# A change to a kernel

A Trainium2 kernel in Tile. Each change is traced through the code before it is run; then its result is given, and at the end why.

## The inputs

From the reference program:

~~~python
kernel_name = 'mk_gnn_ffn_d1_gnn_r8_6ff0ff'
~~~

The reference program's inputs, by name, type and shape:

~~~text
x: float32 [6250, 512]
src: int32 [100000]
dst: int32 [100000]
edge_attr_8: float32 [100000, 8]
L0_gnn_W: float32 [512, 512]
L0_gnn_b: float32 [512]
L0_gnn_w_att_src: float32 [8, 64]
L0_gnn_w_att_dst: float32 [8, 64]
L0_ffn_Wa: float32 [3, 160, 160]
L0_ffn_ba: float32 [3, 160]
L0_ffn_Ws: float32 [3, 160, 160]
L0_ffn_bs: float32 [3, 160]
~~~

## The kernel

This version passes the check below. Parts that the changes do not touch are left out, as marked.

~~~python
import math
import numpy as np
import concourse.bass as bass
import concourse.tile as tile
from concourse import mybir
from concourse.bass import ds
F32 = mybir.dt.float32
BF16 = mybir.dt.bfloat16
I32 = mybir.dt.int32
AF = mybir.ActivationFunctionType
ALU = mybir.AluOpType
AX = mybir.AxisListType
SP_ONLY = [mybir.EngineType.SP]
IN_RANGE = "edge endpoints are node numbers"
P = 128
D = 512
HEADS = 8
HD = 64
HW_ = HD + 1
ROW = HEADS * HW_
CPW = 3
WE = CPW * P
SPAN = 64
EPS = 1e-5
FAR = 99999
NEG = -1.0e30
MAGIC = 12582912.0
RANGE = 80.0
PB = 4
ACT_HEADS = 1
GBUFS = 4
# ... lines 32 to 35 left out
class Plan:
    def __init__(self, n, e):
        self.N, self.E = n, e
        self.NT = NT = -(-n // P)
        self.NP = NT * P
        self.NCH = -(-e // P)
        self.NW = -(-self.NCH // CPW)
        self.W0 = -(-self.NW // 2)
        self.NG = self.W0
# ... lines 45 to 48 left out
        self.TB = TB = min(int(node(self.W0)) // P, NT - 1)
        self.base = [0, TB * P]
        def group_of(t, s):
            w = math.sqrt(min((t + 1) * P, n) / n) * e / WE + 1.0
            return min(max(int(math.ceil(w)) - self.first[s], 0), self.NG - 1)
        self.ready = {}
        for t in range(NT):
            self.ready[t] = self.NG - 1 if t == TB else group_of(t, 0 if t < TB else 1)
        self.early = group_of(TB, 1)
        order = sorted(range(NT), key=lambda t: (self.ready[t], t == TB, t))
        sizes, k = [], NT
        for c in TAIL if NT > 2 * PB else []:
# ... lines 61 to 66 left out
        for c in sizes:
            self.batches.append(order[i : i + c])
# ... lines 69 to 71 left out
    def heads_after(self, g):
        return min(g + 1, self.NG - 1)
    def ring_windows(self, g):
        out = []
        for k in range(P):
            h = g - ((g - k // 2) % (P // 2))
            s = k % 2
            out.append(self.first[s] + h if 0 <= h < self.count[s] else -1)
        return out
def host_arrays(plan, x, src, dst, attr, W, b, wsrc, wdst, Wa, ba, Ws, bs):
    c = np.ascontiguousarray
    f = np.float32
    N, E, NT, NP, NCH, NW = plan.N, plan.E, plan.NT, plan.NP, plan.NCH, plan.NW
    A = {}
    xp = np.zeros((NP, D), f)
    xp[:N] = x
    A["x"] = xp
    xq = xp.reshape(P, NT, 4, P)
    A["xT"] = c(xq.transpose(1, 3, 2, 0)).reshape(NT, P, 4 * P)
    ep = NCH * P
    sp = np.zeros(ep, np.int32)
    sp[:E] = src
    dp = np.full(ep, FAR, np.int32)
    dp[:E] = dst
    dn = np.full(ep, FAR, np.int32)
    dn[: E - 1] = dst[1:]
    ap = np.zeros((ep, HEADS), f)
    ap[:E] = attr
    cho = []
    for g in range(plan.NG):
        for k in range(2):
            for q in range(CPW):
                ch = (plan.first[k] + g) * CPW + q
                cho.append(ch if g < plan.count[k] and ch < NCH else -1)
    cho = np.array(cho)
    good = cho >= 0
    NC = len(cho)
    def chunks(a, fill):
        o = np.full((NC,) + a.shape[1:], fill, a.dtype)
        o[good] = a[cho[good]]
        return o
    A["src_l"] = c(chunks(sp.reshape(NCH, P), 0).T)
    A["dst_l"] = c(chunks(dp.reshape(NCH, P), FAR).T)
    A["dnx_l"] = c(chunks(dn.reshape(NCH, P), FAR).T)
    A["attr_l"] = c(chunks(ap.reshape(NCH, P, HEADS), 0).transpose(1, 0, 2)).reshape(P, NC * HEADS)
    A["src_e"] = c(sp.reshape(NCH, P, 1))
    A["dst_e"] = c(dp.reshape(NCH, P, 1))
    A["attr_e"] = c(ap.reshape(NCH, P, HEADS))
    lo = np.zeros(NW + 1, np.int32)
    lo[:NW] = dp[0 : NW * WE : WE][:NW]
    lo[0] = 0
    lo[NW] = N - 1
    dw = np.full((NW, WE), FAR, np.int32)
    dw.reshape(-1)[:ep] = dp
    NWB = plan.NWB = -(-2 * plan.NG // P)
    dr = np.full((NWB * P, WE), FAR, np.int32)
    lc = np.zeros((NWB * P,), np.int32)
    LW = plan.LW = 4 * -(-(2 * plan.NG) // 4)
    lr = np.full((1, LW), N - 1, np.int32)
    ln = np.full((1, LW), N - 1, np.int32)
    for w in range(NW):
        g, k = plan.group(w)
        dr[2 * g + k] = dw[w]
        lc[2 * g + k] = lo[w]
        lr[0, 2 * g + k] = lo[w]
        ln[0, 2 * g + k] = lo[w + 1]
# ... lines 138 to 143 stand in the diff
        h = plan.heads_after(g)
        for k, w in enumerate(plan.ring_windows(h)):
            if w >= 0:
                lq[k, col] = lo[w]
        w = plan.first[s] + min(g + 1, plan.count[s])
        above.append((lo[w] if w < NW else FAR, (t + 1) * P))
        w = plan.first[s] + h - P // 2
        if w >= plan.first[s]:
            below.append((lo[w], t * P))
    for t in range(NT):
        if t == plan.TB:
            h = plan.heads_after(plan.ready[t])
            w = h - P // 2
            for k, w_ in enumerate(plan.ring_windows(h)):
                if w_ >= 0 and w_ < plan.W0:
                    lq[k, t] = lo[w_]
            if w >= 0:
                below.append((lo[w], t * P))
        else:
            tile_case(t, t, plan.ready[t], 0 if t < plan.TB else 1)
    tile_case(NT, plan.TB, plan.early, 1)
    above.append((lo[plan.W0], plan.TB * P))
    below.append((lo[plan.W0], (plan.TB + 1) * P))
    A["lo_q"] = lq
    nr = max(len(above), len(below))
    ready = np.zeros((1, 2, nr), np.int32)
    need = np.zeros((1, 2, nr), f)
    ready[0, 0], need[0, 0] = FAR, 0
    ready[0, 1], need[0, 1] = 0, FAR
    for k, l in enumerate((above, below)):
        for q, (a, b_) in enumerate(l):
            ready[0, k, q], need[0, k, q] = a, b_
    A["ready"] = ready.reshape(1, 2 * nr)
    A["need"] = need.reshape(1, 2 * nr)
    A["W"] = c(W)
    A["vec"] = c(np.stack([b, wsrc.reshape(-1), wdst.reshape(-1)]).reshape(1, 3 * D))
    feat_rows = [(0, 2), (1, 3)]
    l0 = np.zeros((P, 5 * P), f)
    l1 = np.zeros((P, 2 * P + 2 * 32 + 5 * P), f)
    l2 = np.zeros((P, 4 * 32 + P), f)
    b0 = np.zeros((P, 5), f)
    b1 = np.zeros((P, 5), f)
    b2 = np.zeros((P, 1), f)
    pick = np.zeros((P, 8), f)
    o = 0
    lcol = 2 * P + 64
    for k, (Wt, bt) in enumerate(((Wa, ba), (Ws, bs))):
        l1[:, k * P : (k + 1) * P] = Wt[1][:P, :P].T
        l1[:, 2 * P + 32 * k : 2 * P + 32 * (k + 1)] = Wt[1][P:, :P].T
        for p in range(2):
            q = 2 * k + p
            for col, row in ((0, feat_rows[p][0]), (1, feat_rows[p][1]), (35, 4), (36, 5)):
                l0[row, q * P : (q + 1) * P] = Wt[0][:P, col]
                l0[row, 4 * P + 32 * q : 4 * P + 32 * (q + 1)] = Wt[0][P:, col]
# ... lines 198 to 201 left out
            l1[32 * q : 32 * q + 32, lcol + q * P : lcol + (q + 1) * P] = Wt[1][:P, P:].T
            l1[32 * q : 32 * q + 32, lcol + 4 * P + 32 * q : lcol + 4 * P + 32 * (q + 1)] = Wt[1][P:, P:].T
            for r in ((100,), (100, 101))[p]:
                l2[:, 32 * q + r - 100] = Wt[2][r, :P]
                l2[32 * q : 32 * q + 32, 4 * 32 + 32 * q + r - 100] = Wt[2][r, P:]
                b2[32 * q + r - 100, 0] = bt[2][r]
                pick[32 * q + r - 100, 3 * k + (0 if p == 0 else r - 99)] = 1
    A["l0"], A["l1"], A["l2"], A["fb0"], A["fb1"], A["fb2"] = l0, l1, l2, b0, b1, b2
    K = np.zeros((P, 128 + 64 + 1 + 64 + 16 + 128 + 8), f)
    K[:, 0:128] = np.arange(128)
    K[:, 128:192] = (np.arange(64) + 1) % 64
    K[:, 192] = np.arange(128) % 64
    K[:, 193:257] = np.tile(16 - np.arange(16), 4)
    K[:, 257:273] = np.arange(16) + 1
    K[:, 273:401] = np.eye(128)
    K[:, 401:409] = pick
    A["const"] = K
    return A
def bc(ap, shape):
    return ap.to_broadcast(shape)
def rsqrt_steps(nc, pool, v, n, out):
    i = pool.tile([P, n], I32, name="rs_i")
    t = pool.tile([P, n], F32, name="rs_t")
    yield "V", 0.07
    nc.vector.tensor_scalar(i, v.bitcast(I32), 1, None, op0=ALU.logical_shift_right)
    yield "V", 0.07
    nc.vector.tensor_scalar(i, i, -1.0, float(0x5F3759DF), op0=ALU.mult, op1=ALU.add)
    y = i.bitcast(F32)
    for k in range(3):
        yield "V", 0.07
        nc.vector.tensor_tensor(out=t, in0=y, in1=y, op=ALU.mult)
        yield "V", 0.07
        nc.vector.scalar_tensor_tensor(t, t, -0.5, v, op0=ALU.mult, op1=ALU.mult)
        yield "V", 0.07
        nc.vector.scalar_tensor_tensor(out, t, 1.5, y, op0=ALU.add, op1=ALU.mult)
        y = out
def run_all(steps):
    for _ in steps:
        pass
class Filler:
    def __init__(self):
        self.waiting = {1: [], 2: []}
        self.active = {1: None, 2: None}
    def add(self, stage, make):
        self.waiting[stage].append(make)
    def idle(self):
        return not any(self.waiting.values()) and not any(self.active.values())
    def _advance(self, stage, t):
        a = self.active[stage]
        try:
            a[1] = next(a[0])
            a[2] = t
        except StopIteration as e:
            if DEBUG: print("stage", stage, "done at it", t / 6.25, "waiting", {k: len(v) for k, v in self.waiting.items()})
            self.active[stage] = None
            if e.value is not None:
                self.waiting[stage + 1].append(e.value)
    def pump(self):
        for engine in "VPAS":
            self.slot(engine, 0.0, 1e9, True)
    def slot(self, engine, t, budget, anyhow=False):
        used = 0.0
        for stage in (2, 1):
            while used < budget:
                if self.active[stage] is None:
                    behind = len(self.waiting[2]) + (self.active[2] is not None)
                    if not self.waiting[stage] or (stage == 1 and behind > 1):
                        break
                    self.active[stage] = [self.waiting[stage].pop(0)(), None, 0.0]
                    self._advance(stage, t)
                    if self.active[stage] is None:
                        continue
                steps, (eng, dur, *free), done = self.active[stage]
                if eng != engine or (done > t + used and not free and not anyhow):
                    break
# ... lines 277 to 283 stand in the diff
    PSUM = bass.MemoryType.PSUM
    dram = tc.alloc_tile_pool(name="dram", bufs=1, space=bass.MemoryType.DRAM)
    cp = tc.alloc_tile_pool(name="cp", bufs=1)
    T = dram.tile([NP, ROW], F32, name="T")
    EDM = dram.tile([2 * NP + SPAN, 48], BF16, name="EDM")
    AGG = [dram.tile([NP + P, ROW], F32, name="AGG0"), dram.tile([NP + P, ROW], F32, name="AGG1")]
    ks = cp.tile([P, 409], F32, name="ks")
    nc.sync.dma_start(ks, const)
    iota = ks[:, 0:128]
    cmap = ks[:, 128:192]
    pmod = ks[:, 192:193]
    c16 = ks[:, 193:257]
    i16 = ks[:, 257:273]
    ident = ks[:, 273:401]
# ... lines 298 to 315 stand in the diff
    q0 = cp.tile([P, 5], F32, name="q0")
# ... lines 317 to 436 stand in the diff
        nc.vector.tensor_reduce(out=mm[:, 8:16], in_=esv, axis=AX.X, op=ALU.min)
        nc.vector.tensor_scalar(mm[:, 8:16], mm[:, 8:16], -1.0, None, op0=ALU.mult)
        pm = nq.tile([P, D], F32, name="pq")
        nc.tensor.transpose(pm[:16, :P], mm, ident)
        mc = n1.tile([16, 1], F32, name="mc")
        nc.vector.tensor_reduce(out=mc, in_=pm[:16, :P], axis=AX.X, op=ALU.max)
        mcb = n1.tile([16, P], F32, name="mcb")
        nc.vector.tensor_scalar(mcb, ones[:16, :], mc, None, op0=ALU.mult)
# ... lines 445 to 466 stand in the diff
        stats = p1.tile([P, nt, 2], F32, name="st2")
        X2 = p1.tile([P, nt, 112], F32, name="X2")
        yield "V", 0.1
        nc.vector.tensor_scalar(rs, agv[:, :, :, HD], 1e-37, None, op0=ALU.max)
        yield "V", 0.27
        nc.vector.reciprocal(rs, rs)
        def scale(i):
            nc.vector.tensor_tensor(out=agv[:, i, :, 0:HD], in0=agv[:, i, :, 0:HD], in1=bc(rs[:, i, :, None], [P, HEADS, HD]), op=ALU.mult)
        def add(i):
            xv_ = xs[:, i, :].rearrange("p (h d) -> p h d", h=HEADS)
            nc.vector.tensor_tensor(out=xv_, in0=xv_, in1=agv[:, i, :, 0:HD], op=ALU.add)
        st = [None] * nt
        def stat(i):
            st[i] = p1.tile([P, 6], F32, name=f"bn{i}")
            nc.vector.bn_stats(st[i], xs[:, i, :])
        def aggr(i):
            nc.vector.bn_aggr(stats[:, i, :], st[i])
        stages = (scale, add, stat, aggr)
        for k in range(nt + 3):
            for q in (3, 2, 1, 0):
                if 0 <= k - q < nt:
                    yield "V", (0.07 if q == 3 else 0.6), FREE
                    stages[q](k - q)
        var = p1.tile([P, nt], F32, name="var2")
        rstd = p1.tile([P, nt], F32, name="rstd2")
        nmr = p1.tile([P, nt], F32, name="nmr")
        sc = p1.tile([P, nt], F32, name="sc")
        yield "V", 0.07
        nc.vector.tensor_scalar(var, stats[:, :, 1], EPS, None, op0=ALU.add)
        yield from rsqrt_steps(nc, p1, var, nt, rstd)
        yield "V", 0.07
        nc.vector.scalar_tensor_tensor(nmr, stats[:, :, 0], -1.0, rstd, op0=ALU.mult, op1=ALU.mult)
        yield "V", 0.07, FREE
        nc.vector.tensor_scalar(sc, rstd, 1.0, None, op0=ALU.add)
        for i in range(nt):
            yield ("A", 0.37, FREE) if i else ("A", 0.37)
            nc.scalar.activation(X2[:, i, 0:107], xs[:, i, 0:107], AF.Identity, bias=nmr[:, i : i + 1], scale=rstd[:, i : i + 1])
        for i in range(nt):
            yield "A", 0.71, FREE
            nc.scalar.activation(xs[:, i, :], xs[:, i, :], AF.Identity, bias=nmr[:, i : i + 1], scale=sc[:, i : i + 1])
        V = p1.tile([P, nt, 4, 16], F32, name="V")
        mx = p1.tile([P, nt, 4], F32, name="mx")
        ft = p1.tile([P, nt, 8], F32, name="ft")
        gk = p1.tile([P, nt, 3], F32, name="gk")
# ... lines 511 to 513 left out
        nc.vector.scalar_tensor_tensor(V.rearrange("p t a b -> p t (a b)"), X2[:, :, 16:80], 0.5, bc(c16[:, None, :], [P, nt, 64]),
                                       op0=ALU.is_gt, op1=ALU.mult)
        yield "V", 0.07, FREE
        nc.vector.tensor_scalar(gk, X2[:, :, 0:3], 0.5, None, op0=ALU.is_gt)
        yield "V", 0.34, FREE
        nc.vector.tensor_reduce(out=mx, in_=V, axis=AX.X, op=ALU.max)
        yield "V", 0.08, FREE
        nc.vector.tensor_tensor(out=mk, in0=gk[:, :, 1:3], in1=bc(gk[:, :, 0:1], [P, nt, 2]), op=ALU.mult)
        yield "V", 0.08, FREE
        nc.vector.tensor_scalar(ft[:, :, 0:4], mx, 0.0, 16.0, op0=ALU.is_gt, op1=ALU.mult)
        yield "V", 0.08, FREE
        nc.vector.tensor_tensor(out=ac, in0=mk[:, :, 1:2], in1=gk[:, :, 1:2], op=ALU.mult)
        yield "V", 0.08, FREE
        nc.vector.tensor_tensor(out=ft[:, :, 0:4], in0=ft[:, :, 0:4], in1=mx, op=ALU.subtract)
        yield "V", 0.08, FREE
        nc.vector.tensor_tensor(out=mk[:, :, 1:2], in0=mk[:, :, 1:2], in1=ac, op=ALU.subtract)
# ... lines 530 to 532 left out
        nc.vector.tensor_tensor(out=ac, in0=mk[:, :, 0:1], in1=mk[:, :, 1:2], op=ALU.add)
        yield "P", 0.21 * nt
        pf = pp.tile([P, D], F32, name="pf")
        for i in range(nt):
            nc.tensor.transpose(pf[:6, i * P : (i + 1) * P], ft[:, i, 0:6], ident)
        yield "A", 0.55
        nc.scalar.activation(F[:6, : nt * P], pf[:6, : nt * P], AF.Copy)
        return mk, ac
    def ffn(nt, p1, hp, pp, F, mk, ac, O, store):
# ... lines 542 to 546 left out
        def first(q):
            ps[q] = pp.tile([P, D], F32, name="pg")
            nc.tensor.matmul(ps[q][:, :n], w0[:, q * P : (q + 1) * P], F[:, :n], start=True, stop=True)
        def second(q):
            p_ = ps[q] = pp.tile([P, D], F32, name="pg")
            lcol = 2 * P + 64
            if q < 4:
                k = q // 2
                nc.tensor.matmul(p_[:, :n], w1[:, k * P : (k + 1) * P], H0[:, q, :], start=True, stop=False)
                nc.tensor.matmul(p_[:, :n], w1[:, lcol + q * P : lcol + (q + 1) * P], H0[:, 4, :], start=False, stop=True)
            else:
                nc.tensor.matmul(p_[:, :n], w1[:, lcol + 4 * P : lcol + 5 * P], H0[:, 4, :], start=True, stop=False, skip_group_check=True)
                for c in range(4):
                    k = c // 2
                    nc.tensor.matmul(p_[32 * c : 32 * c + 32, :n], w1[:, 2 * P + 32 * k : 2 * P + 32 * (k + 1)], H0[:, c, :],
                                     start=False, stop=True, tile_position=(0, 32 * c), skip_group_check=True)
        for mm, H, qb, cost in ((first, H0, q0, us), (second, H1, q1, 2 * us)):
            for pair in ((0, 1), (2, 3), (4,)):
# ... lines 565 to 567 left out
                for q in pair:
                    yield ("A", nt / 4 * 0.57, FREE) if q % 2 else ("A", nt / 4 * 0.57)
                    nc.scalar.activation(H[:, q, :], ps[q][:, :n], AF.Relu, bias=qb[:, q : q + 1])
        yield "P", 2 * us
        py = pp.tile([P, D], F32, name="pg")
        nc.tensor.matmul(py[:, :n], w2[:, P : 2 * P], H1[:, 4, :], start=True, stop=False, skip_group_check=True)
        for c in range(4):
            nc.tensor.matmul(py[32 * c : 32 * c + 32, :n], w2[:, 32 * c : 32 * c + 32], H1[:, c, :], start=False, stop=True,
                             tile_position=(0, 32 * c), skip_group_check=True)
        yt = p1.tile([P, n], F32, name="yt")
        yield "A", nt / 4 * 0.57
        nc.scalar.activation(yt, py[:, :n], AF.Identity, bias=q2)
        pz = pp.tile([P, D], F32, name="pg")
# ... lines 581 to 588 left out
        nc.vector.tensor_tensor(out=y, in0=pzv[:, :, 0:3], in1=bc(mk[:, :, 0:1], [P, nt, 3]), op=ALU.mult)
        yield "V", 0.08, FREE
        nc.vector.tensor_tensor(out=y2, in0=pzv[:, :, 3:6], in1=bc(mk[:, :, 1:2], [P, nt, 3]), op=ALU.mult)
        yield "V", 0.08
        nc.vector.tensor_tensor(out=y, in0=y, in1=y2, op=ALU.add)
# ... lines 594 to 596 left out
        nc.vector.scalar_tensor_tensor(y, y, 0.5, bc(ac, [P, nt, 3]), op0=ALU.is_gt, op1=ALU.mult)
        yield "V", 0.08, FREE
        nc.vector.tensor_scalar(y2, y2, MAGIC, None, op0=ALU.add)
        yield "V", 0.08, FREE
        nc.vector.tensor_tensor(out=O[:, :, 160:161], in0=O[:, :, 160:161], in1=y[:, :, 2:3], op=ALU.add)
        yield "V", 0.08, FREE
        nc.vector.tensor_scalar(y2, y2, MAGIC - 1.0, None, op0=ALU.subtract)
        yield "V", 0.08
        nc.vector.tensor_tensor(out=y2, in0=y2, in1=bc(ac, [P, nt, 3]), op=ALU.mult)
        yield "V", 0.2
        nc.vector.tensor_tensor(out=oh, in0=bc(y2[:, :, 0:2, None], [P, nt, 2, 16]), in1=bc(i16[:, None, None, :], [P, nt, 2, 16]), op=ALU.is_equal)
        yield "V", 0.2
        nc.vector.scalar_tensor_tensor(O[:, :, 128:160], oh.rearrange("p t a b -> p t (a b)"), 2.0, O[:, :, 128:160], op0=ALU.mult, op1=ALU.add)
        yield "S", 0.5
        store()
    with tc.tile_pool(name="gp", bufs=GBUFS) as gp, tc.tile_pool(name="sp2", bufs=2) as sp2, tc.tile_pool(name="ep", bufs=1) as ep, \
            tc.tile_pool(name="fp", bufs=1) as fp, tc.tile_pool(name="f2", bufs=2) as f2, tc.tile_pool(name="hp", bufs=1) as hp, \
            tc.tile_pool(name="pA", bufs=1, space=PSUM) as pA, tc.tile_pool(name="pL", bufs=1, space=PSUM) as pL, \
            tc.tile_pool(name="pH", bufs=2, space=PSUM) as pH, tc.tile_pool(name="pF", bufs=1, space=PSUM) as pF, \
            tc.tile_pool(name="pG", bufs=2, space=PSUM) as pG, tc.manual_schedule():
# ... lines 617 to 619 left out
        for r in range(2):
            t_ = ep.tile([P, PB * P], F32, name=f"F{r}")
            nc.vector.memset(t_, 0.0)
            FF.append(t_)
        NR = 5
        EB = []
        for r in range(NR):
            eb = ep.tile([P, 2, 48], BF16, name=f"eb{r}")
            nc.vector.memset(eb, 0.0)
            EB.append(eb)
        LX = pL.tile([P, D], F32, name="LX")
        L = LX[:, 0:WE]
        X = LX[:, WE : WE + CPW * 32].rearrange("p (c w k) -> p c w k", w=2, k=16)
        H2 = ROW // 2
        HV = HEADS - ACT_HEADS
        lo_vals = {}
        class Group:
            def __init__(self, g):
                self.g, self.c0 = g, g * 2 * CPW
                self.per = []
                for k in range(2):
                    w = plan.first[k] + g
                    self.per.append(min(CPW, NCH - w * CPW) if g < plan.count[k] else 0)
                self.nw = 2 if self.per[1] else 1
                self.whole = self.per == [CPW, CPW]
            def gather(self):
                self.G = gp.tile([P, 2 * CPW, ROW], F32, name="G")
                self.Gv = self.G.rearrange("p (w c) (h d) -> p w c h d", w=2, h=HEADS)
                for w in range(2):
                    for j in range(self.per[w]):
                        c = self.c0 + w * CPW + j
                        nc.gpsimd.indirect_dma_start(out=self.G[:, w * CPW + j, :], out_offset=None, in_=T[:, :],
                                                     in_offset=bass.IndirectOffsetOnAxis(ap=src_sb[:, c : c + 1], axis=0))
            def edm(self):
                g = self.g
                if g % 2 == 0:
                    _, rv = nc.values_load_multi_w_load_instructions(
                        lreg[0:1, 2 * g : 2 * g + 4], engines=SP_ONLY, min_val=0, max_val=NP - 1,
# ... lines 658 to 660 left out
                for w in range(self.nw):
                    nc.sync.dma_start(EB[g % NR][64 * w : 64 * w + 64, w, :], EDM[ds(lo_vals[2 * g + w] + plan.base[w], SPAN), :])
            def spread(self):
                blk, k = divmod(2 * self.g, P)
                for w in range(2):
                    nc.tensor.matmul(L[64 * w : 64 * w + 64, :], bc(idb[:, k + w : k + w + 1], [P, 64]), drow[:, blk, :],
# ... lines 667 to 670 left out
            def expand(self):
                eb = EB[self.g % NR]
                for c in range(CPW):
                    for part in range(3):
                        nc.tensor.matmul(X[:, c], self.ST[:, c * P : (c + 1) * P], eb[:, :, 16 * part : 16 * part + 16],
                                         start=(part == 0), stop=(part == 2))
            def parts(self):
                if self.whole:
                    return [(slice(0, 2), slice(0, CPW))]
                return [(slice(w, w + 1), slice(0, n)) for w, n in enumerate(self.per) if n]
            def scores(self, k):
                if k == 0:
                    self.Z = sp2.tile([P, 2, CPW, HEADS], F32, name="Z")
                Xv = X.rearrange("p c w k -> p w c k")
                for w, c in self.parts():
                    Z = self.Z[:, w, c, :]
                    if k == 0:
                        nc.vector.tensor_tensor(out=Z, in0=self.Gv[:, w, c, :, HD], in1=Xv[:, w, c, 0:8], op=ALU.add)
                    elif k == 1:
                        nc.vector.scalar_tensor_tensor(Z, Z, 0.2, Z, op0=ALU.mult, op1=ALU.max)
                    elif k == 2:
                        nc.vector.tensor_tensor(out=Z, in0=Z, in1=Xv[:, w, c, 8:16], op=ALU.subtract)
                    else:
                        nc.vector.tensor_scalar(Z, Z, 0.0, None, op0=ALU.min)
            def exps(self):
                for w, c in self.parts():
                    nc.scalar.activation(self.Gv[:, w, c, :, HD], self.Z[:, w, c, :], AF.Exp)
            def weights(self):
                c0 = self.c0
                self.Wt = sp2.tile([P, 2, CPW, HEADS], F32, name="Wt")
                at = attr_sb[:, c0 * HEADS : (c0 + 2 * CPW) * HEADS].rearrange("p (w c h) -> p w c h", w=2, h=HEADS)
                for w, c in self.parts():
                    nc.vector.tensor_tensor(out=self.Wt[:, w, c, :], in0=self.Gv[:, w, c, :, HD], in1=at[:, w, c, :], op=ALU.mult)
            def select_edges(self):
                c0 = self.c0
                self.S = sp2.tile([P, 2 * CPW, SPAN], F32, name="S")
                nc.vector.tensor_tensor(out=self.S, in0=bc(dloc[:, c0 : c0 + 6, None], [P, 6, SPAN]), in1=bc(cmap[:, None, :], [P, 6, SPAN]),
                                        op=ALU.is_equal)
            def messages(self, engine, w):
# ... lines 710 to 713 left out
                if engine == "V":
                    nc.vector.tensor_tensor(out=G[:, :n, 0:HV, 0:HD], in0=G[:, :n, 0:HV, 0:HD],
                                            in1=bc(Wt[:, :n, 0:HV, None], [P, n, HV, HD]), op=ALU.mult)
                else:
                    for j in range(n):
                        for h in range(HV, HEADS):
                            nc.scalar.activation(G[:, j, h, 0:HD], G[:, j, h, 0:HD], AF.Copy, scale=Wt[:, j, h : h + 1])
            def sums(self):
                self.A = pA.tile([P, 2, 512], F32, name="A")
                for c in range(CPW):
                    for h in range(2):
                        for w in range(self.nw):
                            if c < self.per[w]:
                                nc.tensor.matmul(self.A[64 * w : 64 * w + 64, h, :H2], self.S[:, 3 * w + c, :],
                                                 self.G[:, 3 * w + c, H2 * h : H2 * h + H2], start=(c == 0), stop=(c == self.per[w] - 1),
                                                 tile_position=(0, 64 * w), skip_group_check=True)
            def evacuate(self):
                self.R = sp2.tile([P, 2, H2], F32, name="R")
                k = 64 * self.nw
                nc.scalar.activation(self.R[:k], self.A[:k, :, :H2], AF.Copy)
            def write(self):
                g, Rf = self.g, self.R.rearrange("p a b -> p (a b)")
                for w in range(self.nw):
                    k = SPAN if (w, g) != (0, NG - 1) else SPAN - 1
                    nc.sync.dma_start(AGG[w][ds(lo_vals[2 * g + w] + 1, k), :], Rf[64 * w : 64 * w + k, :])
# ... lines 739 to 743 left out
        class Batch:
            def __init__(self, bi):
# ... lines 746 to 748 left out
                self.xs = f2.tile([P, self.nt, D], F32, name="xs", bufs=3)
                self.done = [False, False]
            def load(self, i):
                t = self.ts[i]
                k = 0 if t <= TB else 1
                r = t * P - plan.base[k]
                nc.sync.dma_start(self.ag[:, i, :], AGG[k][r : r + P, :])
                nc.sync.dma_start(self.xs[:, i, :], x[t * P : (t + 1) * P, :])
            def steps(self):
                F = FF[self.bi % 2]
                mk, ac = yield from residual(self.nt, fp, f2, pF, self.ag, self.xs, F)
                self.done[0] = True
                return lambda: self.more(F, mk, ac)
            def more(self, F, mk, ac):
# ... lines 763 to 765 left out
                yield from ffn(self.nt, fp, hp, pG, F, mk, ac, self.xs, store)
                self.done[1] = True
        class Heads:
            def __init__(self, dest, col, t, bi):
                self.dest, self.col, self.t, self.bi = dest, col, t, bi
            def pick(self):
                self.Q = f2.tile([P, P], F32, name="Q", bufs=4)
                nc.vector.tensor_scalar(self.Q, iota, float(self.t * P), loq[:, self.col : self.col + 1], op0=ALU.add, op1=ALU.is_equal)
            def mm(self):
                self.pq = [pH.tile([P, D], F32, name="ph") for _ in range(2)]
                for h in range(2):
                    nc.tensor.matmul(self.pq[h][:, :H2], self.Q, ring[:, h * H2 : (h + 1) * H2], start=True, stop=True)
            def add(self):
                for h in range(2):
                    a = self.dest[:, h * H2 : (h + 1) * H2]
                    nc.vector.tensor_tensor(out=a, in0=a, in1=self.pq[h][:, :H2], op=ALU.add)
        both = ep.tile([P, ROW], F32, name="both")
        groups = [Group(g) for g in range(NG)]
        def at(g, stage, *a):
            if 0 <= g < NG:
# ... lines 786 to 804 left out
        IT = 6.25
        g = -1
        while g < NG + 3 or not fill.idle():
            g += 1
            t0 = g * IT
            over = g > NG
# ... lines 811 to 877 left out
    with tc.If(flag > 0):
        with tc.tile_pool(name="s1", bufs=1) as s1, tc.tile_pool(name="sP", bufs=1, space=PSUM) as sP, \
                tc.tile_pool(name="sF", bufs=2, space=PSUM) as sF:
            base = s1.tile([P, 1], F32, name="base")
            nc.vector.memset(base, 0.0)
            def edge_scores(j):
# ... lines 884 to 905 left out
                pt = sP.tile([P, D], F32, name="spt")
# ... lines 907 to 964 left out
    plan = Plan(arrs[0].shape[0], arrs[1].shape[0])
# ... lines 966 to 977 left out
~~~

## The check

Each version is built for the chip and then run in the instruction-level simulator with its race detector on. The run must end, and the outputs must be finite and agree with the reference within bounds. A version can fail by a data race, a semaphore race, a deadlock, NaN or inf, wrong values, a read of memory that it has not written, or a refusal by the build. The simulator fills memory that was never written with NaN and refuses most reads of bytes that still belong to an earlier tile. Tile gives a tile its slot at its first write; tiles of one tag take their slots in the order in which the code first writes them, while other ready work may be reordered; a deadlock over slots is found when the kernel is built.

## Change 1, to the kernel above

~~~diff
--- before.py
+++ after.py
@@ -138,6 +138,10 @@
     A["dst_w"] = c(dr.reshape(NWB, P, WE).transpose(1, 0, 2)).reshape(P, NWB * WE)
     A["lo_c"] = c(lc.reshape(NWB, P).T)
     A["lo_r"], A["lon_r"] = lr, ln
+    cv = np.zeros((1, LW), np.int32)
+    for k, rows in ((0, (plan.TB + 1) * P), (1, (NT - plan.TB) * P)):
+        cv[0, k : 2 * plan.NG : 2] = np.minimum(SPAN * np.arange(plan.NG), rows - SPAN)
+    A["cov"] = cv
     lq = np.full((P, NT + 1), -1, np.int32)
     above, below = [], []
     def tile_case(col, t, g, s):
@@ -277,7 +281,7 @@
                 used += dur
                 self._advance(stage, max(done if free else 0.0, t + used + 0.12))
 def program(tc, plan, x, xT, src_l, dst_l, dnx_l, attr_l, src_e, dst_e, attr_e, dst_w, lo_r, lon_r,
-            lo_c, lo_q, ready, need, W, vec, l0, l1, l2, fb0, fb1, fb2, const, out):
+            cov, lo_c, lo_q, ready, need, W, vec, l0, l1, l2, fb0, fb1, fb2, const, out):
     nc = tc.nc
     N, NT, NP, NCH, NG, NWB = plan.N, plan.NT, plan.NP, plan.NCH, plan.NG, plan.NWB
     NC, LW, TB = 2 * CPW * NG, plan.LW, plan.TB
@@ -298,18 +302,17 @@
     pick = ks[:, 401:409]
     src_sb = cp.tile([P, NC], I32, name="src_sb")
     attr_sb = cp.tile([P, NC * HEADS], F32, name="attr_sb")
-    loi = cp.tile([1, LW], I32, name="loi")
     lreg = cp.tile([1, LW], I32, name="lreg")
     dloc = cp.tile([P, NC], F32, name="dloc")
     drow = cp.tile([P, NWB, WE], BF16, name="drow")
     loq = cp.tile([P, NT + 1], F32, name="loq")
     idb = cp.tile([P, P], BF16, name="idb")
-    nc.vector.tensor_copy(idb, ident)
     bad = cp.tile([1, 8], F32, name="bad")
-    nc.vector.memset(bad, 0.0)
     ones = cp.tile([P, P], F32, name="ones")
-    nc.vector.memset(ones, 1.0)
     mxb = cp.tile([P, 16], F32, name="mxb")
+    ES = cp.tile([P, NT, HEADS], F32, name="ES")
+    EV = cp.tile([P, NT, 16], F32, name="EV")
+    E3 = cp.tile([P, NT, 3, 16], BF16, name="E3")
     w0 = cp.tile([P, 5 * P], F32, name="w0")
     w1 = cp.tile([P, 2 * P + 64 + 5 * P], F32, name="w1")
     w2 = cp.tile([P, 2 * P], F32, name="w2")
@@ -317,120 +320,183 @@
     q1 = cp.tile([P, 5], F32, name="q1")
     q2 = cp.tile([P, 1], F32, name="q2")
     with tc.tile_pool(name="n1", bufs=1) as n1, tc.tile_pool(name="n2", bufs=2) as n2, \
-            tc.tile_pool(name="n3", bufs=3) as n3, tc.tile_pool(name="np", bufs=3, space=PSUM) as npp, \
-            tc.tile_pool(name="nq", bufs=2, space=PSUM) as nq:
-        vb = n1.tile([P, 3 * D], F32, name="vb")
-        nc.scalar.dma_start(vb, vec.to_broadcast([P, 3 * D]))
-        WT = n1.tile([P, 4, D], F32, name="WT")
-        for oc in range(4):
-            wt = n2.tile([P, D], F32, name="wt")
-            nc.sync.dma_start(wt, W[oc * P : (oc + 1) * P, :])
-            ms = n2.tile([P, 1], F32, name="ms")
-            nc.vector.tensor_reduce(out=ms, in_=wt, axis=AX.X, op=ALU.add)
-            nc.vector.tensor_scalar(ms, ms, 1.0 / D, None, op0=ALU.mult)
-            nc.vector.tensor_scalar(wt, wt, ms, None, op0=ALU.subtract)
-            pt = npp.tile([P, D], F32, name="pt")
-            for kc in range(4):
-                nc.tensor.transpose(pt[:, kc * P : (kc + 1) * P], wt[:, kc * P : (kc + 1) * P], ident)
-            nc.scalar.activation(WT[:, :, oc * P : (oc + 1) * P], pt.rearrange("p (k o) -> p k o", k=4), AF.Copy)
-        ES = n1.tile([P, NT, HEADS], F32, name="ES")
-        EV = n1.tile([P, NT, 16], F32, name="EV")
+            tc.tile_pool(name="n3", bufs=3) as n3, tc.tile_pool(name="n4", bufs=4) as n4, \
+            tc.tile_pool(name="np", bufs=4, space=PSUM) as npp, \
+            tc.tile_pool(name="nq", bufs=1, space=PSUM) as nq, tc.manual_schedule():
         xv = x.rearrange("(p t) d -> p t d", t=NT)
         Tv = T.rearrange("(p t) d -> p t d", t=NT)
-        NB = 7
-        for t0 in range(0, NT, NB):
-            nb = min(NB, NT - t0)
-            stats = n2.tile([P, NB, 2], F32, name="stats")
-            for i in range(nb):
-                xr = n3.tile([P, D], F32, name="xr")
-                nc.scalar.dma_start(xr, xv[:, t0 + i, :])
-                st = n2.tile([P, 6], F32, name="bn_st")
-                nc.vector.bn_stats(st, xr)
-                nc.vector.bn_aggr(stats[:, i, :], st)
-            var = n2.tile([P, NB], F32, name="var")
-            nc.vector.tensor_scalar(var[:, :nb], stats[:, :nb, 1], EPS, None, op0=ALU.add)
-            rstd = n2.tile([P, NB], F32, name="rstd")
-            run_all(rsqrt_steps(nc, n2, var[:, :nb], nb, rstd[:, :nb]))
-            for i in range(nb):
-                t = t0 + i
-                xt = n3.tile([P, D], F32, name="xt")
-                nc.sync.dma_start(xt, xT[t])
-                ph = npp.tile([P, D], F32, name="pt")
-                for kc in range(4):
-                    nc.tensor.matmul(ph, xt[:, kc * P : (kc + 1) * P], WT[:, kc, :], start=(kc == 0), stop=(kc == 3))
-                u = n2.tile([P, D], F32, name="u")
-                nc.vector.scalar_tensor_tensor(u, ph, rstd[:, i : i + 1], vb[:, 0:D], op0=ALU.mult, op1=ALU.add)
-                tr = n3.tile([P, HEADS, HW_], F32, name="tr")
-                uv = u.rearrange("p (h d) -> p h d", h=HEADS)
-                hv = tr[:, :, 0:HD]
-                nc.vector.scalar_tensor_tensor(hv, uv, 0.2, uv, op0=ALU.mult, op1=ALU.max)
-                for k in range(2):
-                    m = n2.tile([P, HEADS, HD], F32, name=f"m{k}")
-                    wv = vb[:, (k + 1) * D : (k + 2) * D].rearrange("p (h d) -> p h d", h=HEADS)
-                    nc.gpsimd.tensor_tensor(out=m, in0=hv, in1=wv, op=ALU.mult)
-                    o = ES[:, t, :] if k == 0 else EV[:, t, 0:HEADS]
-                    nc.vector.tensor_reduce(out=o, in_=m, axis=AX.X, op=ALU.add)
-                nc.scalar.activation(tr[:, :, HD : HW_], ES[:, t, :, None], AF.Copy)
-                nc.sync.dma_start(Tv[:, t, :], tr.rearrange("p h d -> p (h d)"))
+        RB = 7
+        LEAD = RB + 1
+        xr, xt, pt, tr, m01 = {}, {}, {}, {}, {}
+        nm = n1.tile([P, NT], F32, name="nm")
+        ssq = n1.tile([P, NT], F32, name="ssq")
+        rstd = n1.tile([P, NT], F32, name="rstd")
+        waste = n1.tile([P, D], F32, name="waste")
+        def load_x(t):
+            if t < NT:
+                xr[t] = n4.tile([P, D], F32, name="xr")
+                nc.scalar.dma_start(xr[t], xv[:, t, :])
+        def load_xT(t):
+            if t < NT:
+                xt[t] = n4.tile([P, D], F32, name="xt")
+                nc.sync.dma_start(xt[t], xT[t])
+        def stats(t):
+            if t < NT:
+                nc.scalar.activation(waste, xr[t], AF.Copy, scale=-1.0 / D, accum_out=nm[:, t : t + 1])
+                nc.scalar.activation(waste, xr[t], AF.Square, bias=nm[:, t : t + 1], accum_out=ssq[:, t : t + 1])
+        def rstd_steps(t0):
+            n = min(RB, NT - t0)
+            var = n2.tile([P, RB], F32, name="var")
+            yield "V", 0.07
+            nc.vector.tensor_scalar(var[:, :n], ssq[:, t0 : t0 + n], 1.0 / D, EPS, op0=ALU.mult, op1=ALU.add)
+            yield from rsqrt_steps(nc, n2, var[:, :n], n, rstd[:, t0 : t0 + n])
+        wts, pw = [], []
+        for oc in range(4):
+            wt = n4.tile([P, D], F32, name="wt")
+            nc.sync.dma_start(wt, W[oc * P : (oc + 1) * P, :])
+            wts.append(wt)
+        for t in range(4):
+            load_x(t)
+        for t in range(4):
+            load_xT(t)
+        vb = n1.tile([P, 3 * D], F32, name="vb")
+        nc.sync.dma_start(vb, vec.to_broadcast([P, 3 * D]))
+        nc.vector.memset(bad, 0.0)
+        nc.vector.memset(ones, 1.0)
         zr = n1.tile([P, ROW], F32, name="zr")
-        nc.vector.memset(zr, 0.0)
-        for k, tiles in ((0, TB + 1), (1, NT - TB)):
-            for t in range(tiles):
-                nc.scalar.dma_start(AGG[k][t * P : (t + 1) * P, :], zr)
-        nc.scalar.dma_start(loi, lo_r)
-        nc.scalar.dma_start(src_sb, src_l)
+        nc.gpsimd.memset(zr, 0.0)
+        z = n1.tile([P, 48], BF16, name="z")
+        nc.gpsimd.memset(z, 0.0)
+        nc.vector.tensor_copy(idb, ident)
+        WT = n1.tile([P, 4, D], F32, name="WT")
+        ms = n1.tile([P, 4], F32, name="ms")
+        for oc in range(4):
+            wt = wts[oc]
+            nc.scalar.activation(waste, wt, AF.Copy, scale=-1.0 / D, accum_out=ms[:, oc : oc + 1])
+            nc.vector.tensor_scalar(wt, wt, ms[:, oc : oc + 1], None, op0=ALU.add)
+            p_ = npp.tile([P, D], F32, name="pt")
+            for kc in range(4):
+                nc.tensor.transpose(p_[:, kc * P : (kc + 1) * P], wt[:, kc * P : (kc + 1) * P], ident)
+            nc.vector.tensor_copy(WT[:, :, oc * P : (oc + 1) * P], p_.rearrange("p (k o) -> p k o", k=4))
+        for t in range(LEAD):
+            stats(t)
+            load_x(t + 4)
+        run_all(rstd_steps(0))
+        loi = n1.tile([1, LW], I32, name="loi")
+        lon = n1.tile([1, LW], I32, name="lon")
+        cvi = n1.tile([1, LW], I32, name="cvi")
         ti = n1.tile([P, NC], I32, name="ti")
         tj = n1.tile([P, NC], I32, name="tj")
-        nc.scalar.dma_start(ti, dst_l)
-        nc.scalar.dma_start(tj, dnx_l)
         lob = n1.tile([P, LW], I32, name="lob")
-        nc.scalar.dma_start(lob, lo_r.to_broadcast([P, LW]))
         dw = n1.tile([P, NWB, WE], I32, name="dw")
-        nc.scalar.dma_start(dw, dst_w.rearrange("p (b e) -> p b e", b=NWB))
         lci = n1.tile([P, NWB], I32, name="lci")
-        nc.scalar.dma_start(lci, lo_c)
         lqi = n1.tile([P, NT + 1], I32, name="lqi")
-        nc.scalar.dma_start(lqi, lo_q)
-        nc.sync.dma_start(attr_sb, attr_l)
-        nc.scalar.dma_start(w0, l0)
-        nc.scalar.dma_start(w1, l1)
-        nc.scalar.dma_start(w2, l2)
-        nc.scalar.dma_start(q0, fb0)
-        nc.scalar.dma_start(q1, fb1)
-        nc.scalar.dma_start(q2, fb2)
-        nc.vector.tensor_tensor(
-            out=dloc.rearrange("p (w c) -> p w c", c=CPW), in0=ti.rearrange("p (w c) -> p w c", c=CPW),
-            in1=bc(lob[:, : 2 * NG, None], [P, 2 * NG, CPW]), op=ALU.subtract)
-        lcf = n1.tile([P, NWB], F32, name="lcf")
-        nc.vector.tensor_copy(lcf, lci)
-        for blk in range(NWB):
-            nc.vector.tensor_scalar(drow[:, blk, :], dw[:, blk, :], lcf[:, blk : blk + 1], None, op0=ALU.subtract)
-        nc.vector.tensor_copy(loq, lqi)
-        lv, lrv = (a.rearrange("p (g k) -> p g k", k=2) for a in (loi, lreg))
-        nc.vector.tensor_scalar(lrv[:, :, 0:1], lv[:, :, 0:1], (TB + 1) * P - 1, None, op0=ALU.min)
-        nc.vector.tensor_scalar(lrv[:, :, 1:2], lv[:, :, 1:2], plan.base[1], 0, op0=ALU.subtract, op1=ALU.max)
-        v = n1.tile([P, NC], F32, name="v")
-        nc.vector.tensor_tensor(out=v, in0=tj, in1=ti, op=ALU.is_lt)
-        vs = n1.tile([P, 1], F32, name="vs")
-        nc.vector.tensor_reduce(out=vs, in_=v, axis=AX.X, op=ALU.add)
-        pv = nq.tile([P, D], F32, name="pq")
-        nc.tensor.matmul(pv[0:1, 0:1], vs, ones[:, 0:1], start=True, stop=True)
-        nc.vector.tensor_copy(bad[:, 0:1], pv[0:1, 0:1])
-        lon = n1.tile([1, LW], I32, name="lon")
-        nc.scalar.dma_start(lon, lon_r)
-        sp = n1.tile([1, LW], F32, name="sp")
-        nc.vector.tensor_tensor(out=sp, in0=lon, in1=loi, op=ALU.subtract)
-        nc.vector.tensor_scalar(sp, sp, SPAN - 0.5, None, op0=ALU.is_gt)
-        nc.vector.tensor_reduce(out=bad[:, 1:2], in_=sp, axis=AX.X, op=ALU.add)
         nr = ready.shape[1] // 2
         rd = n1.tile([1, 2, nr], I32, name="rd")
         nd = n1.tile([1, 2, nr], F32, name="nd")
-        nc.scalar.dma_start(rd, ready.rearrange("a (k n) -> a k n", k=2))
-        nc.scalar.dma_start(nd, need.rearrange("a (k n) -> a k n", k=2))
+        lcf = n1.tile([P, NWB], F32, name="lcf")
+        v = n1.tile([P, NC], F32, name="v")
+        vs = n1.tile([P, 1], F32, name="vs")
+        sp = n1.tile([1, LW], F32, name="sp")
         df = n1.tile([1, 2, nr], F32, name="df")
-        nc.vector.tensor_tensor(out=df[:, 0, :], in0=rd[:, 0, :], in1=nd[:, 0, :], op=ALU.is_lt)
-        nc.vector.tensor_tensor(out=df[:, 1, :], in0=rd[:, 1, :], in1=nd[:, 1, :], op=ALU.is_ge)
-        nc.vector.tensor_reduce(out=bad[:, 2:3], in_=df.rearrange("p k n -> p (k n)"), axis=AX.X, op=ALU.add)
+        bx = n1.tile([1, 2], F32, name="bx")
+        cf = n1.tile([1, LW], F32, name="cf")
+        aux = [
+            (loi, lo_r), (lon, lon_r), (cvi, cov), (rd, ready.rearrange("a (k n) -> a k n", k=2)),
+            (nd, need.rearrange("a (k n) -> a k n", k=2)), (ti, dst_l), (tj, dnx_l), (lob, lo_r.to_broadcast([P, LW])),
+            (dw, dst_w.rearrange("p (b e) -> p b e", b=NWB)), (lci, lo_c), (lqi, lo_q), (src_sb, src_l), (attr_sb, attr_l),
+            (w0, l0), (w1, l1), (w2, l2), (q0, fb0), (q1, fb1), (q2, fb2), (EDM[NP : NP + SPAN, :], z[:SPAN, :]),
+        ]
+        for k, rows in ((0, (0, TB * P)), (1, (0, (NT - 1 - TB) * P))):
+            for r in sorted(set(rows)):
+                aux.append((AGG[k][r : r + P, :], zr))
+        def index_steps():
+            yield
+            nc.vector.tensor_tensor(out=sp, in0=lon, in1=loi, op=ALU.subtract)
+            nc.vector.tensor_scalar(sp, sp, SPAN - 0.5, None, op0=ALU.is_gt)
+            yield
+            nc.vector.tensor_reduce(out=bad[:, 1:2], in_=sp, axis=AX.X, op=ALU.add)
+            nc.vector.tensor_tensor(out=df[:, 0, :], in0=rd[:, 0, :], in1=nd[:, 0, :], op=ALU.is_lt)
+            nc.vector.tensor_tensor(out=df[:, 1, :], in0=rd[:, 1, :], in1=nd[:, 1, :], op=ALU.is_ge)
+            yield
+            nc.vector.tensor_reduce(out=bad[:, 2:3], in_=df.rearrange("p k n -> p (k n)"), axis=AX.X, op=ALU.add)
+            yield
+            nc.vector.tensor_tensor(out=v, in0=tj, in1=ti, op=ALU.is_lt)
+            yield
+            nc.vector.tensor_reduce(out=vs, in_=v, axis=AX.X, op=ALU.add)
+            pv = nq.tile([P, D], F32, name="pq")
+            nc.tensor.matmul(pv[0:1, 0:1], vs, ones[:, 0:1], start=True, stop=True)
+            yield
+            nc.vector.tensor_copy(bad[:, 0:1], pv[0:1, 0:1])
+            nc.vector.tensor_tensor(
+                out=dloc.rearrange("p (w c) -> p w c", c=CPW), in0=ti.rearrange("p (w c) -> p w c", c=CPW),
+                in1=bc(lob[:, : 2 * NG, None], [P, 2 * NG, CPW]), op=ALU.subtract)
+            yield
+            nc.vector.tensor_reduce(out=bx[:, 0:1], in_=bad[:, 0:3], axis=AX.X, op=ALU.add)
+            nc.vector.tensor_copy(lcf, lci)
+            nc.vector.tensor_scalar(bx[:, 1:2], bx[:, 0:1], 1.0, None, op0=ALU.min)
+            for blk in range(NWB):
+                yield
+                nc.vector.tensor_scalar(drow[:, blk, :], dw[:, blk, :], lcf[:, blk : blk + 1], None, op0=ALU.subtract)
+            nc.vector.tensor_copy(loq, lqi)
+            yield
+            lv, lrv = (a.rearrange("p (g k) -> p g k", k=2) for a in (loi, sp))
+            nc.vector.tensor_scalar(lrv[:, :, 0:1], lv[:, :, 0:1], (TB + 1) * P - 1, None, op0=ALU.min)
+            nc.vector.tensor_scalar(lrv[:, :, 1:2], lv[:, :, 1:2], plan.base[1], 0, op0=ALU.subtract, op1=ALU.max)
+            yield
+            nc.vector.tensor_tensor(out=cf, in0=cvi, in1=sp, op=ALU.subtract)
+            yield
+            nc.vector.scalar_tensor_tensor(lreg, cf, bx[:, 1:2], sp, op0=ALU.mult, op1=ALU.add)
+        work = index_steps()
+        chain = iter(())
+        for t in range(NT + 3):
+            if t >= 2:
+                for _ in range(2):
+                    if aux:
+                        o, i_ = aux.pop(0)
+                        nc.sync.dma_start(o, i_)
+            if t < NT:
+                pt[t] = npp.tile([P, D], F32, name="pt")
+                for kc in range(4):
+                    nc.tensor.matmul(pt[t], xt[t][:, kc * P : (kc + 1) * P], WT[:, kc, :], start=(kc == 0), stop=(kc == 3))
+            stats(t + LEAD)
+            load_x(t + LEAD + 4)
+            load_xT(t + 4)
+            if (t + 1) % RB == 0 and t + 1 < NT:
+                chain = rstd_steps(t + 1)
+            next(chain, None)
+            next(chain, None)
+            k = t - 1
+            if 0 <= k < NT:
+                u = n2.tile([P, D], F32, name="u")
+                nc.vector.scalar_tensor_tensor(u, pt[k], rstd[:, k : k + 1], vb[:, 0:D], op0=ALU.mult, op1=ALU.add)
+                next(chain, None)
+                tr[k] = n4.tile([P, HEADS, HW_], F32, name="tr")
+                uv = u.rearrange("p (h d) -> p h d", h=HEADS)
+            j = t - 2
+            red = [(tr[j][:, :, HD], m01[j][0]), (EV[:, j, 0:HEADS], m01[j][1])] if 0 <= j < NT else []
+            if red:
+                nc.vector.tensor_reduce(out=red[0][0], in_=red[0][1], axis=AX.X, op=ALU.add)
+                next(chain, None)
+            if 0 <= k < NT:
+                nc.vector.scalar_tensor_tensor(tr[k][:, :, 0:HD], uv, 0.2, uv, op0=ALU.mult, op1=ALU.max)
+                next(chain, None)
+                m01[k] = []
+                for q in range(2):
+                    m = n2.tile([P, HEADS, HD], F32, name=f"m{q}")
+                    wv = vb[:, (q + 1) * D : (q + 2) * D].rearrange("p (h d) -> p h d", h=HEADS)
+                    nc.gpsimd.tensor_tensor(out=m, in0=tr[k][:, :, 0:HD], in1=wv, op=ALU.mult)
+                    m01[k].append(m)
+            if red:
+                nc.sync.dma_start(Tv[:, j, :], tr[j].rearrange("p h d -> p (h d)"))
+                nc.vector.tensor_reduce(out=red[1][0], in_=red[1][1], axis=AX.X, op=ALU.add)
+                next(chain, None)
+                nc.scalar.activation(ES[:, j, :, None], tr[j][:, :, HD : HW_], AF.Copy)
+            if t >= 8 and (t % 2 == 0 or t > 30):
+                next(work, None)
+            next(chain, None)
+        run_all(work)
+        assert not aux
         mm = n1.tile([P, 16], F32, name="mm")
         esv = ES.rearrange("p t h -> p h t")
         nc.vector.tensor_reduce(out=mm[:, 0:8], in_=esv, axis=AX.X, op=ALU.max)
@@ -445,22 +511,18 @@
         pb = nq.tile([P, D], F32, name="pq")
         nc.tensor.matmul(pb[:, 0:16], mcb, ident[:16, :16], start=True, stop=True)
         nc.vector.tensor_copy(mxb, pb[:, 0:16])
-        sr = n1.tile([1, 8], F32, name="sr")
-        nc.vector.tensor_tensor(out=sr, in0=mxb[0:1, 0:8], in1=mxb[0:1, 8:16], op=ALU.add)
-        nc.vector.tensor_scalar(sr, sr, RANGE, None, op0=ALU.is_le)
-        nc.vector.tensor_scalar(sr, sr, -1.0, 1.0, op0=ALU.mult, op1=ALU.add)
-        nc.vector.tensor_reduce(out=bad[:, 3:4], in_=sr, axis=AX.X, op=ALU.add)
-        nc.vector.tensor_tensor(out=EV[:, :, 8:16], in0=EV[:, :, 0:8], in1=bc(mxb[:, None, 0:8], [P, NT, 8]), op=ALU.add)
-        nc.vector.scalar_tensor_tensor(EV[:, :, 8:16], EV[:, :, 8:16], 0.2, EV[:, :, 8:16], op0=ALU.mult, op1=ALU.max)
-        E3 = n1.tile([P, NT, 3, 16], BF16, name="E3")
-        for k in range(3):
-            nc.vector.tensor_copy(E3[:, :, k, :], EV)
-            if k < 2:
-                nc.vector.tensor_tensor(out=EV, in0=EV, in1=E3[:, :, k, :], op=ALU.subtract)
-        nc.sync.dma_start(EDM[0:NP, :].rearrange("(p t) c -> p t c", t=NT), E3.rearrange("p t k c -> p t (k c)"))
-        z = n1.tile([P, 48], BF16, name="z")
-        nc.vector.memset(z, 0.0)
-        nc.sync.dma_start(EDM[NP : NP + SPAN, :], z[:SPAN, :])
+    nc.vector.tensor_tensor(out=EV[:, :, 8:16], in0=EV[:, :, 0:8], in1=bc(mxb[:, None, 0:8], [P, NT, 8]), op=ALU.add)
+    nc.vector.scalar_tensor_tensor(EV[:, :, 8:16], EV[:, :, 8:16], 0.2, EV[:, :, 8:16], op0=ALU.mult, op1=ALU.max)
+    for k in range(3):
+        nc.vector.tensor_copy(E3[:, :, k, :], EV)
+        if k < 2:
+            nc.vector.tensor_tensor(out=EV, in0=EV, in1=E3[:, :, k, :], op=ALU.subtract)
+    nc.sync.dma_start(EDM[0:NP, :].rearrange("(p t) c -> p t c", t=NT), E3.rearrange("p t k c -> p t (k c)"))
+    sr = cp.tile([1, 8], F32, name="sr")
+    nc.vector.tensor_tensor(out=sr, in0=mxb[0:1, 0:8], in1=mxb[0:1, 8:16], op=ALU.add)
+    nc.vector.tensor_scalar(sr, sr, RANGE, None, op0=ALU.is_le)
+    nc.vector.tensor_scalar(sr, sr, -1.0, 1.0, op0=ALU.mult, op1=ALU.add)
+    nc.vector.tensor_reduce(out=bad[:, 3:4], in_=sr, axis=AX.X, op=ALU.add)
     def residual(nt, p1, p2, pp, ag, xs, F):
         agv = ag.rearrange("p t (h d) -> p t h d", h=HEADS)
         rs = p1.tile([P, nt, HEADS], F32, name="rs")
~~~

### Trace

**Step 1. The diff in order.**
- `host_arrays`: new `A["cov"]`, shape [1, LW]. `program` takes `cov` after `lon_r`.
- Constant pool: `loi` leaves `cp`. `ES`, `EV`, `E3` and `sr` move into it. The memsets of `bad` and `ones` and the `idb` copy move later.
- Prologue: it is now software-pipelined under `tc.manual_schedule()`. Tags are `xr`, `xt`, `wt`, `tr` (4 buffers), `u`, `m0`, `m1`, `var`, `rs_*` (2), PSUM `pt` (4) and `pq` (1).
- LayerNorm statistics move from `bn_stats` to ScalarE `accum_out`.
- `AGG` zeroing shrinks to at most two tiles per array. `lreg` becomes a blend of `sp` and `cov`.
- The `EV`/`E3`/`EDM`/`sr` tail is placed outside the pools.

**Step 2. `cov`.** `cv[0, k : 2 * plan.NG : 2]` selects NG columns and the right side has NG values, so the shapes agree. `NT` and `LW` are locals set before it. Does `program` receive it? The call site is left out. The keys of `A` equal the parameter names, yet their order differs (`lo_c` is inserted before `lo_r`), which fits binding by name. That cannot be settled on the printed lines.

**Step 3. Loads of x.** `load_x(0..3)` fills four `xr` slots. The lead loop runs `stats(0)`, `load_x(4)`, up to `stats(7)`, `load_x(11)`. Each load reuses the slot of the tile just reduced. Main trip t=0 runs `stats(8)` then `load_x(12)`, which reuses the slot of `xr[8]`. Past NT both are skipped by `if t < NT`. All readers of a slot's old tile precede its new first write in code, so no circular slot wait arises.

**Step 4. `xt` and `pt`.** At t=0 the matmuls read `xt[0]`, then `load_xT(4)` takes that slot. `pt` is shared with the four weight transposes, each evacuated by `tensor_copy(WT...)` before `pt[0]` is written. At t=4, `pt[4]` takes the slot of `pt[0]`, read by `u` at t=1. Banks: 4 + 1 = 5 of 8. `pq` has one slot: `pv` is copied in the next `work` step, `pm` follows after `run_all(work)`, and `pb` follows the reduce of `pm`. Each reuse waits only on earlier code.

**Step 5. Statistics.** Copy with `scale=-1.0 / D` and `accum_out=nm[...]` gives minus the mean. Square with `bias=nm` sums (x − mean)² into `ssq`. `var` is ssq/D + EPS. This equals the earlier biased variance, and the ScalarE page allows an accumulator output and per-partition bias. The Vector page warns that an accumulator output used as the next operand is stale without a semaphore. Here Tile tracks `nm` as an ordinary operand and generates the wait. For W, `ms` is minus the mean and is added, the same centring as before.

**Step 6. Is `rstd` ready when `u` reads it?** `run_all(rstd_steps(0))` fills columns 0–6 after `stats(0..7)`. At t=6, `stats(14)` precedes `chain = rstd_steps(7)`, which needs `ssq` 7–13. The generator yields 1 + 2 + 9 = 12 times, so 13 `next` calls finish it. Each full trip makes 2 + 1 + 1 + 1 + 1 + 1 = 7. Trips 6 and 7 make 14, and `rstd[7]` is first read at t=8. A middle chain made at t=20 for column 21 has the same 14 calls before t=22. A short final chain at t0=NT−1 still gets trips NT−2 and NT−1 in full. The margin is one call, plus two more at the head of the trip that reads.

**Step 7. Head products.** At t=2, k=1 and j=0. `tensor_reduce` writes `tr[0][:, :, HD]` from `m0` of tile 0, then GpSimd writes `m0`/`m1` of tile 1, then `m1` of tile 0 is reduced. Two slots hold tiles 0 and 1. Tile 2's `m1` at t=3 takes the slot whose reader ran at t=2. The T store comes after columns 0–63 and column 64 of `tr` are both written. `ES` is copied from `tr` later, within the four-slot life. The last trip, t=NT+1, handles j=NT−1; trip NT+2 has no tile.

**Step 8. Queue cycles.** SP at trip t waits for PE t (the `xt` slot) and VectorE t (the `tr` store). VectorE waits for PE t−1 and earlier GpSimd work. PE t waits for an `xt` load issued at t−4. ScalarE waits for its own loads and VectorE's reduce. Every wait points back in code order, so issue in code order cannot close a cycle.

**Step 9. Auxiliary loads.** Two are popped per trip from t=2: `loi`,`lon`; `cvi`,`rd`; `nd`,`ti`; `tj`,`lob`; `dw`,`lci`; then `lqi`,`src_sb` at t=7. The first `next(work)` is at t=8 and only reaches a bare yield. All tiles read by `index_steps` therefore have their writer before the read. There are at most 24 entries against 2(NT+1) pops, which suffices from NT=11; the `t > 30` test suggests NT is larger.

**Step 10. `lreg`.** `bad[:, 0:3]` are all computed before `bx`. With no violation `bx[:, 1:2]` is 0 and `lreg` equals the clipped `sp`. Values are integers far below 2^24, so fp32 is exact. `sp` is reused after its first reduce, in VectorE order with tracked accesses. Padding columns come from N−1 and cv=0, both finite. With a violation the row starts are at most rows − 64, and the write of 64 rows from start + 1 fits `NP + P`.

**Step 11. Does any read AGG row stay unwritten?** A window writes lo+1 through lo+64. `bad[:,1:2]` stays 0 only if the next lo is at most lo+63, so consecutive windows leave no gap. Row 0 is in a zeroed tile. Stream 0 ends with 63 rows, reaching lo[W0], which lies in tile TB; that tile is zeroed at `TB * P`. Stream 1 starts inside its tile 0, zeroed, and `lo[NW] = N - 1` ends in its last tile, zeroed at `(NT-1-TB)*P`. A middle tile t is loaded after group `ready[t]`, and the `above` list demands that the next window's lo be at least (t+1)·P, so its rows are written. If that fails, `bad[:,2:3]` is set; the handling of the flag is partly left out. Rows without edges still receive zeros from the 64-column `S`. Zero writes precede window writes to the same DRAM tile, and Tile tracks them.

**Step 12. Tail and space.** `EV`, `E3`, `ES`, `mxb` now live in `cp`, so they survive the pool exit. `EDM[NP:NP+SPAN]` is written from `z`, memset earlier. GpSimd touches only SBUF. `ES`, `EV` and `E3` add 192·NT bytes, a few KiB; the total cannot be formed from the printed lines. No printed line reads the removed `cp` copy of `loi`.

**Step 13. Weighing.** No fault was followed to a failure. The riskiest access is the load of middle AGG tiles that are no longer zeroed; `bad[:, 1:2]` with `SPAN - 0.5` and the `above` condition close it for inputs without a violation. Residual risk lies in the unseen call site, the space total and ScalarE's accumulator form. The forecast is a pass.

Verdict before the run: it passes the check (chance of passing: 81 in 100).

### Result

The version passed the check.

## Why change 1 passed

A near version deadlocked:

~~~text
DeadlockException: Deadlock detected!
Tile xr_241 (needed by I-242, InstDMACopy from kernel.py::338) is waiting for a slot of tag 'xr' (without tag= or offset=, a tile's tag is its name) of pool 'n4' (bufs=4); all of that tag's slots are held by xr_194, xr_198, xr_202, xr_206.
Tile tr_361 (needed by I-363, InstTensorScalarPtr from kernel.py::483) is waiting for a slot of tag 'tr' (without tag= or offset=, a tile's tag is its name) of pool 'n4' (bufs=4); all of that tag's slots are held by tr_265, tr_286, tr_311, tr_336.
[cut]
~~~

From that version to this one:

~~~diff
--- before.py
+++ after.py
@@ -451,7 +451,4 @@
         chain = iter(())
         for t in range(NT + 3):
-            load_x(t + LEAD + 4)
-            if t + 4 < NT:
-                load_xT(t + 4)
             if t >= 2:
                 for _ in range(2):
@@ -464,4 +461,6 @@
                     nc.tensor.matmul(pt[t], xt[t][:, kc * P : (kc + 1) * P], WT[:, kc, :], start=(kc == 0), stop=(kc == 3))
             stats(t + LEAD)
+            load_x(t + LEAD + 4)
+            load_xT(t + 4)
             if (t + 1) % RB == 0 and t + 1 < NT:
                 chain = rstd_steps(t + 1)
~~~

The place most easily broken is the issue order in the pipelined loop. `xr` has four slots in `n4`, and both its loads (`nc.scalar.dma_start`) and its readers (`stats`) are issued on ScalarE under `tc.manual_schedule()`. After the lead loop the slots hold `xr[8]` to `xr[11]`. At t=0 `load_x(12)` needs the slot of `xr[8]`, whose readers are the two activations of `stats(8)`. The passing version writes `stats(t + LEAD)` first and `load_x(t + LEAD + 4)` after it.

The near version put the load at the head of the trip. The load then waits for a release by instructions behind it on the same engine. The message fits: `xr_241` waits, with all four slots held, most likely by `xr[8]` to `xr[11]`. `tr_361` is likely a consequence, since a `tr` tile's last reader is the ScalarE copy into `ES`, stuck behind that load.

`load_xT(t + 4)` moved too, from before its slot's matmuls to after them. Its load is on SP and its reader on PE, and the printed part names no `xt` tile, so its share is unproven.

The deciding rule, that a slot's old readers must come before its next first write on an in-order engine, follows from the code and the slot message.

The trace in hindsight. The forecast was right. Step 3 decided it: "`stats(8)` then `load_x(12)`, which reuses the slot of `xr[8]`" is the very order that the near version broke, and step 8 adds that every wait points back in code order.

The 13 `next` calls against 14, the 24 auxiliary entries and the 192·NT bytes all recount.

Step 13 named the AGG loads as riskiest, although the near fault lay in step 3's loads. Steps 2, 11 and 12 met left-out lines: the call site, part of the flag's handling and the space total. The pass settles the call site, the build's space and the accumulator form in the simulator; it settles nothing about the chip.

To carry over. When a prologue is hand-pipelined under a manual schedule, check for each rotating tag that the old tile's last reader is written before the load that takes its slot, above all where both are issued on the same engine.
